# A change to a kernel

A Trainium2 kernel in raw Bass. Each change is traced through the code before it is run; then its result is given, and at the end why.

## The inputs

From the reference program:

~~~python
kernel_name = 'mk_conv_preact_d2_conv_nchw32_r4_d6d470'
~~~

The reference program's inputs, by name, type and shape:

~~~text
x: float32 [8, 32, 64, 64]
L0_conv_W_ih_f: float32 [64, 32]
L0_conv_W_hh_f: float32 [64, 16]
L0_conv_b_ih_f: float32 [64]
L0_conv_b_hh_f: float32 [64]
L0_conv_W_ih_b: float32 [64, 32]
L0_conv_W_hh_b: float32 [64, 16]
L0_conv_b_ih_b: float32 [64]
L0_conv_b_hh_b: float32 [64]
L0_conv_W_lin: float32 [32, 32]
L0_conv_b_lin: float32 [32]
L1_conv_conv_w: float32 [32, 32, 3, 3]
L1_conv_conv_b: float32 [32]
L1_conv_offx_dw_w: float32 [32, 1, 3, 3]
L1_conv_offx_dw_b: float32 [32]
L1_conv_offx_bn_g: float32 [32]
L1_conv_offx_bn_b: float32 [32]
L1_conv_offx_pw_w: float32 [9, 32, 1, 1]
L1_conv_offx_pw_b: float32 [9]
L1_conv_offy_dw_w: float32 [32, 1, 3, 3]
L1_conv_offy_dw_b: float32 [32]
L1_conv_offy_bn_g: float32 [32]
L1_conv_offy_bn_b: float32 [32]
L1_conv_offy_pw_w: float32 [9, 32, 1, 1]
L1_conv_offy_pw_b: float32 [9]
L1_conv_dscx_w: float32 [32, 32, 9]
L1_conv_dscy_w: float32 [32, 32, 9]
L1_conv_fus_w: float32 [32, 96, 1, 1]
L1_conv_fus_bn_g: float32 [32]
L1_conv_fus_bn_b: float32 [32]
~~~

## The kernel

This version passes the check below. Parts that the changes do not touch are left out, as marked.

~~~python
import concourse.bass as bass
from concourse import mybir
from contextlib import ExitStack
F32 = mybir.dt.float32
BF16 = mybir.dt.bfloat16
P = 128
Q = 4
C = 32
S = 64
PIX = S * S
L = 2 * PIX
HID = 16
K = 9
SEQ = 2 * S
DQ = Q * HID
GROUP = 4
NG = S // GROUP
ROWS = 8
CH = ROWS * S
NCH = L // CH
PAD = S + 2
PARTS = 3
ONE_ROW = 3 * C + PARTS * K
NROW = ONE_ROW + 2
HROWS = ROWS // 2
SL = HROWS * S
NSEL = Q * 4 + 2
GN_EPS = 1e-5
BN_EPS = 1e-5
GN1, GN2, BN, BNF = range(4)
(V_BLIN, V_CONVB, V_FG, V_FB, V_G1, V_G2) = range(6)
V_DWB, V_BNG, V_BNB, V_PWB = 6, 8, 10, 12
NVEC = 14
def build(nc, x, wx, whh, wlin, gate_bias, gate_ind, cw, fus, dsc, dwd, pw, dm, vec, avg, sel, pos, out):
    ACT = mybir.ActivationFunctionType
    ALU = mybir.AluOpType
    AX = mybir.AxisListType
    ds = bass.ds
    ctx = ExitStack()
    with ctx:
        def sb(name, shape, dt=F32):
            return ctx.enter_context(nc.sbuf_tensor(name, shape, dt))
        def sem(name):
            return ctx.enter_context(nc.semaphore(name))
# ... lines 45 to 61 left out
        psum = ctx.enter_context(nc.psum_tensor("psum", [P, 8 * CH], F32))
        ps = [psum[:, i * CH:(i + 1) * CH] for i in range(8)]
        xv = xs[:, :].rearrange("p (b f t) -> p b f t", b=2, f=S)
        xg = img[:, 0:L].rearrange("p (b f t) -> p b f t", b=2, f=S)
        pad = img[:, :].rearrange("p (b h w) -> p b h w", b=2, h=PAD)
        acc = seq[:, 0:L]
        hall = seq[:, 0:L].rearrange("p (f b t) -> p f b t", f=S, b=2)
        accv = acc.rearrange("p (b h w) -> p b h w", b=2, h=S)
        o = 0
        def region(n):
            nonlocal o
            o += n
            return wide[:, o - n:o]
        wx_s = region(2 * 4 * DQ).rearrange("p (d g m) -> p d g m", d=2, g=4)
        whh_s = region(4 * P).rearrange("p (g m) -> p g m", g=4)
        wlin_s = region(P)
        gb_f = region(2 * P)[0:12, :].rearrange("p (a m) -> p a m", a=2)
        gb_r = region(P)[0:12, :]
        gb_1 = region(P // 2)[0:12, :].bitcast(BF16)
        gb_2 = region(P // 2)[0:12, :].bitcast(BF16)
        gb_f32 = region(P // 2)
        gb_b = gb_f32.bitcast(BF16)
        gi_f32 = region(2 * GROUP * S)
        gi_b = gi_f32.bitcast(BF16)
        cells = region(2 * 5 * S).rearrange("p (b g n) -> p b g n", b=2, g=5)
        prod = region(2 * 2 * S).rearrange("p (b n) -> p b n", b=2)
        tc_ = region(2 * S).rearrange("p (b n) -> p b n", b=2)
        hst = region(2 * GROUP * SEQ).rearrange("p (s n) -> p s n", s=2 * GROUP)
        xst = region(2 * 2 * GROUP * SEQ).rearrange("p (s d f n) -> p s d f n", s=2, d=2, f=GROUP)
        dsc_s = region(2 * K * P)[0:C, :].rearrange("p (a k m) -> p a k m", a=2, k=K)
        f23_s = region(3 * C)[0:C, :].rearrange("p (a m) -> p a m", a=3)
        assert o <= 2 * L
        h_x = wide[:, 0:L]
        h_y = wide[:, L:2 * L]
        hxv = h_x.rearrange("p (b h w) -> p b h w", b=2, h=S)
        hyt = h_y.rearrange("p (b w h) -> p b w h", b=2, w=S)
        def hy_chunk(n, rows=slice(0, P)):
            r0 = n % (NCH // 2) * ROWS
            return hyt[rows, n // (NCH // 2), :, r0:r0 + ROWS]
        o = 0
        wcv = wc[:, :, :].rearrange("p a (k o) -> p a k o", k=K)
        xc = region(2 * SL).rearrange("p (a n) -> p a n", a=2)
        vt = region(2 * 4 * Q * SL).rearrange("p (a k q n) -> p a k q n", a=2, k=4, q=Q)
        v8 = region(2 * 2 * SL).rearrange("p (a q n) -> p a q n", a=2, q=2)
        yt = region(2 * Q * HROWS * P).rearrange("p (a q r m) -> p a q r m", a=2, q=Q, r=HROWS)
        oc = region(SL).bitcast(BF16).rearrange("p (a n) -> p a n", a=2)
        assert o <= 2 * L
        fin = h_y
# ... lines 110 to 117 left out
        ob = [offs[:, a * L:(a + 1) * L] for a in range(2)]
        x_in = [sem(f"x_in{n}") for n in range(4)]; lstm_in = sem("lstm_in"); conv_in = sem("conv_in"); misc_in = sem("misc_in")
        pos_in = sem("pos_in"); dmask_in = sem("dmask_in"); act_turn = sem("act_turn"); stored = sem("stored"); stored_pool = sem("stored_pool")
        mean_in = sem("mean_in"); mean_out = sem("mean_out"); dev_in = sem("dev_in")
        var_out = sem("var_out"); sqrt_in = sem("sqrt_in"); sqrt_out = sem("sqrt_out")
        norm_done = sem("norm_done"); link = sem("link")
        xg_ready = sem("xg_ready"); x1_act = sem("x1_act"); gb_ready = sem("gb_ready"); gb_zero = sem("gb_zero"); halved = sem("halved")
        gates_ready = [sem(f"gates_ready{b}") for b in range(2)]
        sig_ready = [sem(f"sig_ready{b}") for b in range(2)]
        prod_ready = [sem(f"prod_ready{b}") for b in range(2)]
        c_ready = [sem(f"c_ready{b}") for b in range(2)]
        tc_ready = [sem(f"tc_ready{b}") for b in range(2)]
        h_ready = [sem(f"h_ready{b}") for b in range(2)]
        xst_ready = sem("xst_ready"); x_used = sem("x_used")
        hf_stored = sem("hf_stored"); h_stored = sem("h_stored"); h_last = sem("h_last")
        pool_turn = sem("pool_turn")
        lin_ready = sem("lin_ready"); x1_ready = sem("x1_ready")
        fuse_mm = sem("fuse_mm"); zeroed = sem("zeroed"); fuse_ev = sem("fuse_ev"); pool_chain = sem("pool_chain")
        pad_zero = sem("pad_zero"); pad_ready = [sem(f"pad_ready{b}") for b in range(2)]
        conv_mm = sem("conv_mm"); conv_ev = sem("conv_ev"); hx_mm = sem("hx_mm"); hx_ev = sem("hx_ev")
        hy_mm = sem("hy_mm"); hy_ev = sem("hy_ev")
        relu_x = sem("relu_x"); relu_y = sem("relu_y")
        off_mm, part1, rest1, part2, rest2, part3 = ([sem(f"{n}{a}") for a in "xy"]
                                                     for n in ("off_mm", "part1", "rest1", "part2", "rest2", "part3"))
        y8_zero = sem("y8_zero"); y8_half = sem("y8_half"); y8_read = sem("y8_read"); v8_ready = sem("v8_ready")
        xc_ready = sem("xc_ready"); oc_ready = sem("oc_ready"); d_ready = sem("d_ready"); d_read = sem("d_read"); v_ready = sem("v_ready")
        y_ready = sem("y_ready"); y_read = sem("y_read"); y8_ready = sem("y8_ready")
        out_ready = sem("out_ready"); out_read = sem("out_read"); fin_relu = sem("fin_relu"); fin_ready = sem("fin_ready")
        def pad_rows(b, row, dy, dx, n):
            return pad[:, b, ds(row + dy, n), dx:dx + S]
        def stream_gates(b, j):
            c0 = (4 * (j // GROUP) + 2 * b) * CH
            return psum[:, c0:c0 + 2 * CH].rearrange("p (g f t) -> p g f t", g=4, f=GROUP)[:, :, j % GROUP]
        UNROLL = 2 * GROUP
        HATS = 9
        def hat_tile(par, i):
            return v8[:, par, :, :] if i == 8 else vt[:, par, i // 2, 2 * (i % 2):2 * (i % 2) + 2, :]
        USES, Y8_USE = 10, 0
        def use_bank(par, u):
            return ps[(0, 2, 1)[u % 3] if par == 0 else (2, 0, 1)[u % 3]]
        def use_free(par, u):
            return (-2, 0, -1)[u] if u < 3 else u - 2
        def hat_use(i):
            return i if i < Y8_USE else i + 1
        Y_BANK, O_BANK = (3, 4, 5, 6), 7
        PAIRS = 5
        NORM_BANK = 7
        PLACES = {0: 0, 2: 1, 1: 2}
        TURN = (0, 2, 1)
# ... lines 167 to 173 left out
        X_PLACE = {n: i for jobs in CONV_ROUNDS for i, (j, n) in enumerate(jobs) if j == 1}
        def conv_bank(m, i):
            return ps[4 * (m % 2) + i]
        ROUNDS = 4
        RC = NCH // ROUNDS
        FUSED_AT = K * C
        BY_ACT = tuple(range(1, NCH, 3))
        def by_act(n):
            return sum(1 for m in BY_ACT if m <= n)
        def by_dve(n):
            return n + 1 - by_act(n)
        block = ctx.enter_context(nc.Block())
        def load_x(queue, n, qs):
            b, rows = n // 2, slice((n % 2) * S // 2, (n % 2 + 1) * S // 2)
            for q in qs:
                queue.dma_start(xv[C * q:C * q + C, b, rows], x[2 * q + b, :, rows, :]).then_inc(x_in[n], 16)
        def store_out(queue, c, qs, landed):
            b, h0 = c // 4, 16 * (c % 4)
            for q in qs:
                queue.dma_start(out[2 * q + b, :, h0:h0 + 16, :],
                                fin.rearrange("p (b h w) -> p b h w", b=2, h=S)[C * q:C * q + C, b, h0:h0 + 16]
                                ).then_inc(landed, 16)
        @block.sync
        def _(sp):
            for n in range(4):
                load_x(sp, n, (0, 1))
            sp.dma_start(wx_s, wx).then_inc(lstm_in, 16)
            sp.dma_start(whh_s, whh).then_inc(lstm_in, 16)
            sp.dma_start(wlin_s, wlin).then_inc(lstm_in, 16)
            sp.wait_ge(lin_ready, NCH)
            sp.dma_start(dmask, dm.bitcast(BF16)).then_inc(dmask_in, 16)
            sp.wait_ge(conv_ev, NCH)
            sp.wait_ge(norm_done, BN + 1)
            for a in range(2):
                sp.dma_start(ob[a][ONE_ROW + 1:ONE_ROW + 2, :], pos.bitcast(BF16)).then_inc(pos_in, 16)
            for c in range(8):
                sp.wait_ge(fin_ready, c + 1)
                store_out(sp, c, (0, 1), stored)
            sp.wait_ge(stored, 16 * 8 * 2)
        @block.gpsimd
        def _(pool):
            chain = [0]
            def step(ins):
                chain[0] += 1
                ins.then_inc(pool_chain, 1)
                pool.wait_ge(pool_chain, chain[0])
            nc.gpsimd.memset(gi_f32, 0.0)
            nc.gpsimd.memset(gb_f32, 0.0).then_inc(gb_zero, 1)
            nc.gpsimd.memset(y8[:, :, :, :, :], 0.0).then_inc(y8_zero, 1)
            nc.gpsimd.memset(cells, 0.0)
            nc.gpsimd.memset(hst, 0.0).then_inc(zeroed, 1)
            nc.gpsimd.nop().then_inc(h_stored, 2)
            def stage_x(rows, rows_b, par):
                nc.gpsimd.tensor_copy(xst[:, par, 0].rearrange("p f (b t) -> p f b t", b=2),
                                      xg[:, :, rows, :].rearrange("p b f t -> p f b t"))
                nc.gpsimd.tensor_copy(xst[:, par, 1, ::-1].rearrange("p f (b t) -> p f b t", b=2),
                                      xg[:, :, rows_b, :].rearrange("p b f t -> p f b t")).then_inc(xst_ready, 1)
            def store_h(rows, rows_b, par, count, stores, staged):
                for b in range(2):
                    pool.wait_ge(h_ready[b], count)
                pool.wait_ge(xst_ready, staged)
                pool.sem_inc(pool_turn, 1)
                tile = hst[:, par * GROUP:(par + 1) * GROUP]
                nc.gpsimd.tensor_copy(hall[0:DQ, rows].rearrange("p f b t -> p f (b t)"), tile[0:DQ]).then_inc(hf_stored, 1)
                pool.wait_ge(hf_stored, stores)
                pool.sem_inc(pool_turn, 1)
                nc.gpsimd.tensor_copy(hall[DQ:P, rows_b].rearrange("p f b t -> p f (b t)"), tile[DQ:P, ::-1]
                                      ).then_inc(h_stored, 1)
            def halve(w, by):
                return nc.gpsimd.tensor_scalar(w, w, by, 1.0, ALU.mult, ALU.mult)
            pool.wait_ge(lstm_in, 16 * 5)
            pool.sem_inc(pool_turn, 1)
            halve(wx_s[:, :, 1:4, :], 0.5)
            halve(whh_s[:, 0, :], 0.5)
            halve(whh_s[:, 1:4, :], 0.25)
            halve(wlin_s, 0.5).then_inc(halved, 1)
            pool.wait_ge(xst_ready, 1)
            stage_x(ds(GROUP, GROUP), ds(S - 2 * GROUP, GROUP), 1)
            with pool.Fori(0, NG // 2 - 1) as it:
                for par in range(2):
                    pool.wait_ge(x_used, it * 2 + (par + 1))
                    pool.wait_ge(h_stored, it * 2 + (par + 2))
                    pool.sem_inc(pool_turn, 1)
                    stage_x(ds(it * (2 * GROUP) + (par + 2) * GROUP, GROUP),
                            ds(it * (-2 * GROUP) + (S - (par + 3) * GROUP), GROUP), par)
                    store_h(ds(it * (2 * GROUP) + par * GROUP, GROUP),
                            ds(it * (-2 * GROUP) + (S - (par + 1) * GROUP), GROUP), par,
                            it * (2 * GROUP) + ((par + 1) * GROUP + 1), it * 2 + (par + 1), it * 2 + (par + 3))
            store_h(ds(S - 2 * GROUP, GROUP), ds(GROUP, GROUP), 0, S - GROUP + 1, NG - 1, NG)
            pool.wait_ge(h_stored, 2 + NG - 1)
            pool.wait_ge(x_used, NG)
            nc.gpsimd.memset(pad[:, :, 0:PAD:PAD - 1, :], 0.0).then_inc(pad_zero, 1)
            nc.gpsimd.memset(pad[:, :, 1:1 + S, 0:PAD:PAD - 1], 0.0).then_inc(pad_zero, 1)
            for a in range(2):
                pool.wait_ge(off_mm[a], 2 * ROUNDS)
            def last_hat(par):
                nc.gpsimd.tensor_scalar(v8[:, par], v8[:, par], 1.0, 1.0, ALU.min, ALU.subtract).then_inc(v8_ready, 1)
            def chunk(a, b, r, g, fresh):
                for par in range(2):
                    if not fresh:
                        pool.wait_ge(d_ready, r * (2 * HATS) + (2 * HATS * g + HATS * par - HATS))
                    r4 = ds(r * ROWS + (1 + HROWS * par), HROWS)
                    src = pad[:, b, r4, 1:1 + S] if a == 0 else pad[:, b, 1:1 + S, r4].rearrange("p h w -> p w h")
                    nc.gpsimd.tensor_copy(oc[0:NROW, par, :], offs[0:NROW, ds(r * CH + (a * L + b * PIX + par * SL), SL)]
                                          ).then_inc(oc_ready, 1)
                    if not fresh:
                        pool.wait_ge(d_read, r * (2 * USES) + (2 * USES * g + USES * par - USES))
                    nc.gpsimd.tensor_copy(xc[:, par, :].rearrange("p (r n) -> p r n", r=HROWS), src).then_inc(xc_ready, 1)
                    if not fresh:
                        last_hat(par)
            pool.wait_ge(pos_in, 32)
            for a in range(2):
                pool.wait_ge(part3[a], 2 * ROUNDS)
            for a in range(2):
                for b in range(2):
# ... lines 289 to 291 left out
                    if g0 == NCH:
                        pool.wait_ge(y_ready, Q * 2 * NCH)
                        step(nc.gpsimd.tensor_copy(wc[:, 0, :], wc[:, 1, :]))
                    with pool.Fori(1 if g0 == 0 else 0, 8) as r:
                        chunk(a, b, r, g0, False)
            for par in range(2):
                pool.wait_ge(d_read, 2 * 2 * NCH * USES + USES * par - USES)
                last_hat(par)
            for c in range(8):
                pool.wait_ge(fin_ready, c + 1)
                store_out(pool, c, (2, 3), stored_pool)
            pool.wait_ge(stored_pool, 16 * 8 * 2)
        @block.scalar
        def _(act):
# ... lines 306 to 312 left out
            def norm_sqrt(i, n):
                act.wait_ge(sqrt_in, i + 1)
                nc.scalar.activation(nt[:, 3, 0:n], nt[:, 2, 0:n], ACT.Sqrt).then_inc(sqrt_out, 1)
            norm_sqrt(GN1, 2)
            act.wait_ge(norm_done, GN1 + 1)
            nc.scalar.activation(xg[:, 1], xv[:, 1], ACT.Identity, bias=coef[:, GN1, 1, 1:2],
                                 scale=coef[:, GN1, 0, 1:2]).then_inc(xg_ready, 1)
            act.dma_start(dsc_s, dsc).then_inc(conv_in, 16)
            act.dma_start(f23_s[:, 0:3, :], fus[1]).then_inc(conv_in, 16)
# ... lines 322 to 325 left out
            act.dma_start(sels[:, :, :], sel.bitcast(BF16)).then_inc(conv_in, 16)
            def gate_functions(b, j, count):
                act.wait_ge(gates_ready[b], count)
                nc.scalar.activation(cells[:, b, 0:4, :], stream_gates(b, j), ACT.Tanh).then_inc(sig_ready[b], 1)
            def cell_tanh(b, count):
                act.wait_ge(c_ready[b], count)
                nc.scalar.activation(tc_[:, b], cells[:, b, 4, :], ACT.Tanh, scale=0.5).then_inc(tc_ready[b], 1)
            def act_step(j, count):
                for b in range(2):
                    gate_functions(b, j, count)
                    cell_tanh(b, count)
# ... lines 337 to 362 left out
                    def evacuate(own, at):
                        src = conv_bank(m, i)[at, :]
                        if j == 2:
                            to, src = hy_chunk(n, own), src.rearrange("p (h w) -> p w h", h=ROWS)
                        else:
                            to = acc[own, n * CH:(n + 1) * CH]
                        return nc.scalar.activation(to, src, ACT.Identity, bias=bias[at, 0:1])
# ... lines 370 to 378 left out
            def relu_y_round(rd):
                v = h_y[:, rd * RC * CH:(rd + 1) * RC * CH]
                nc.scalar.activation(v, v, ACT.Relu, bias=coef[:, BN, 1, 1:2], scale=coef[:, BN, 0, 1:2]
                                     ).then_inc(relu_y, 1)
            def parts_x(rd):
                for ready, done in ((off_mm[0], part1[0]), (rest1[0], part2[0]), (rest2[0], part3[0])):
                    for n in range(2):
                        act.wait_ge(ready, 2 * rd + n + 1)
                        nc.scalar.activation(ob[0][0:ONE_ROW + 1, (RC * rd + 2 * n) * CH:(RC * rd + 2 * n + 2) * CH],
                                             psum[0:ONE_ROW + 1, 2 * n * CH:(2 * n + 2) * CH], ACT.Identity,
                                             bias=vecs[0:ONE_ROW + 1, V_PWB:V_PWB + 1]).then_inc(done, 1)
                    if done is part1[0] and rd + 1 < ROUNDS:
                        relu_y_round(rd + 1)
# ... lines 392 to 412 left out
        def _(dve):
            chain = [0]
            def step(ins):
                chain[0] += 1
                ins.then_inc(link, 1)
                dve.wait_ge(link, chain[0])
            def norm(i, n, eps, gamma, beta):
# ... lines 420 to 430 left out
                dve.wait_ge(var_out, i + 1)
                v.tensor_scalar(t[2], gv, float(eps), None, ALU.add).then_inc(sqrt_in, 1)
                dve.wait_ge(sqrt_out, i + 1)
                step(v.reciprocal(t[4], t[3]))
# ... lines 435 to 437 left out
                step(v.tensor_tensor(sc, t[4], t[5], ALU.mult))
                if gamma is not None:
                    step(v.tensor_tensor(sc, sc, gamma, ALU.mult))
                step(v.tensor_tensor(t[7], t[6], sc, ALU.mult))
                if beta is None:
                    ins = v.tensor_scalar(sh, t[7], -1.0, None, ALU.mult)
                else:
                    ins = v.tensor_tensor(sh, beta, t[7], ALU.subtract)
                ins.then_inc(norm_done, 1)
                dve.wait_ge(norm_done, i + 1)
            def stats_of(src, b, lo=0, hi=NCH // 2):
                for r in range(lo, hi):
                    n = b * (NCH // 2) + r
                    last = nc.vector.bn_stats(stats[:, n, :], src(b, r))
                return last
            def aggregate(n):
                for j in range(n):
                    k = NCH // n
                    last = nc.vector.bn_aggr(mv[:, j, :], stats[:, j * k:(j + 1) * k, :])
                step(last)
# ... lines 458 to 463 left out
            dve.wait_ge(misc_in, 32)
            norm(GN1, 2, GN_EPS, None, None)
            nc.vector.tensor_scalar(xg[:, 0], xv[:, 0], coef[:, GN1, 0, 0:1], coef[:, GN1, 1, 0:1],
                                    ALU.mult, ALU.add).then_inc(xg_ready, 1)
            dve.wait_ge(lstm_in, 16 * 5)
            dve.wait_ge(gb_zero, 1)
            step(nc.vector.tensor_tensor(gb_r, gb_f[:, 0, :], gb_f[:, 1, :], ALU.add))
            step(nc.vector.tensor_copy(gb_1, gb_r))
            step(nc.vector.scalar_tensor_tensor(gb_r, gb_1, vecs[0:12, V_G1:V_G1 + 1], gb_r, ALU.mult, ALU.add))
            step(nc.vector.tensor_copy(gb_2, gb_r))
            nc.vector.scalar_tensor_tensor(gb_b[0:12, :], gb_2, vecs[0:12, V_G2:V_G2 + 1], gb_r,
                                           ALU.mult, ALU.add).then_inc(gb_ready, 1)
            dve.wait_ge(xg_ready, 2)
            nc.vector.tensor_copy(xst[:, 0, 0].rearrange("p f (b t) -> p f b t", b=2),
                                  xg[:, :, 0:GROUP, :].rearrange("p b f t -> p f b t"))
            nc.vector.tensor_copy(xst[:, 0, 1, ::-1].rearrange("p f (b t) -> p f b t", b=2),
                                  xg[:, :, S - GROUP:S, :].rearrange("p b f t -> p f b t")).then_inc(xst_ready, 1)
            dve.wait_ge(zeroed, 1)
            for b in range(2):
                nc.vector.nop().then_inc(h_ready[b], 1)
            def cell(b, count):
                dve.wait_ge(sig_ready[b], count)
                nc.vector.scalar_tensor_tensor(prod[:, b].rearrange("p (g n) -> p g n", g=2), cells[:, b, 1:3, :], 1.0,
                                               cells[:, b, 0:5:4, :], ALU.add, ALU.mult).then_inc(prod_ready[b], 1)
                dve.wait_ge(prod_ready[b], count)
                nc.vector.scalar_tensor_tensor(cells[:, b, 4, :], prod[:, b, S:2 * S], 0.5, prod[:, b, 0:S],
                                               ALU.mult, ALU.add).then_inc(c_ready[b], 1)
            def hidden(b, j, count, group=None):
                if group is not None:
                    dve.wait_ge(h_stored, group)
                dve.wait_ge(tc_ready[b], count)
                nc.vector.scalar_tensor_tensor(hst[:, j, b * S:(b + 1) * S], cells[:, b, 3, :], 1.0, tc_[:, b],
                                               ALU.add, ALU.mult).then_inc(h_ready[b], 1)
            def dve_step(j, count, group):
                for b in range(2):
                    cell(b, count)
                    hidden(b, j, count, group if b == 0 and j % GROUP == 0 else None)
            with dve.Fori(0, S // UNROLL) as it:
                for st in range(UNROLL):
                    dve_step(st, it * UNROLL + (st + 1), it * 2 + (st // GROUP + 1))
            for b in range(2):
                dve.wait_ge(h_ready[b], S + 1)
            tile = hst[:, GROUP:2 * GROUP]
            nc.vector.tensor_copy(hall[0:DQ, S - GROUP:S].rearrange("p f b t -> p f (b t)"), tile[0:DQ])
            nc.vector.tensor_copy(hall[DQ:P, 0:GROUP].rearrange("p f b t -> p f (b t)"), tile[DQ:P, ::-1]
                                  ).then_inc(h_last, 1)
            def stats_x1(c):
                dve.wait_ge(x1_ready, 2 * by_dve(2 * c + 1))
                dve.wait_ge(x1_act, by_act(2 * c + 1))
                for b in range(2):
                    last = nc.vector.bn_stats(stats[:, b * (NCH // 2) + c, :], flat(xs)(b, c))
                return last
            for n in range(NCH):
                if n not in BY_ACT:
                    dve.wait_ge(lin_ready, n + 1)
                    for b in range(2):
# ... lines 520 to 526 left out
            aggregate(2)
            norm(GN2, 2, GN_EPS, None, None)
            dve.wait_ge(pad_zero, 2)
            nc.vector.tensor_scalar(pad[:, 0, 1:1 + S, 1:1 + S], xv[:, 0], coef[:, GN2, 0, 0:1],
                                    coef[:, GN2, 1, 0:1], ALU.mult, ALU.add).then_inc(pad_ready[0], 1)
            for m, jobs in enumerate(CONV_ROUNDS):
                for i, (j, n) in enumerate(jobs):
                    if j == 1:
                        v = h_x[:, n * CH:(n + 1) * CH]
                        dve.wait_ge(hx_mm, n + 1)
                        nc.vector.tensor_scalar(v, conv_bank(m, i)[:, :], vecs[:, V_DWB:V_DWB + 1], None, ALU.add
                                                ).then_inc(hx_ev, 1)
                for j, n in jobs:
# ... lines 540 to 550 left out
            def relu_round(rd):
                v = h_x[:, rd * RC * CH:(rd + 1) * RC * CH]
                step(nc.vector.tensor_scalar(v, v, coef[:, BN, 0, 0:1], coef[:, BN, 1, 0:1], ALU.mult, ALU.add))
                nc.vector.tensor_scalar(v, v, 0.0, None, ALU.max).then_inc(relu_x, 1)
            def parts_y(rd):
                for ready, done in ((off_mm[1], part1[1]), (rest1[1], part2[1]), (rest2[1], part3[1])):
                    for n in range(2):
                        dve.wait_ge(ready, 2 * rd + n + 1)
                        nc.vector.tensor_scalar(ob[1][0:ONE_ROW + 1, (RC * rd + 2 * n) * CH:(RC * rd + 2 * n + 2) * CH],
                                                psum[0:ONE_ROW + 1, (RC + 2 * n) * CH:(RC + 2 * n + 2) * CH],
                                                vecs[0:ONE_ROW + 1, V_PWB + 1:V_PWB + 2], None, ALU.add).then_inc(done, 1)
                    if done is part1[1] and rd + 1 < ROUNDS:
                        relu_round(rd + 1)
            relu_round(0)
            for rd in range(ROUNDS):
                parts_y(rd)
            nc.vector.nop().then_inc(out_read, 2)
            def hats(r, g, par, between=None):
                for k in range(PAIRS - 1):
                    if k == 0:
# ... lines 571 to 577 left out
                    nc.vector.tensor_scalar(v, v, 1.0, 1.0, ALU.min, ALU.subtract).then_inc(v_ready, 1)
                    if k == 2 and between is not None:
                        gather(*between)
            def evac_y(r, g, par, q):
                dve.wait_ge(y_ready, r * (2 * Q) + (g * 2 * Q + par * Q + q + 2))
                nc.vector.tensor_copy(yt[:, par, q:q + 2], psum[:, Y_BANK[q] * CH:(Y_BANK[q] + 2) * CH].rearrange(
                    "p (q r m) -> p q r m", q=2, r=HROWS)).then_inc(y_read, 1)
            def gather(a, b, r, par, count, before=None):
                dve.wait_ge(out_ready, count)
                if before is not None:
                    dve.wait_ge(out_read, count + 1)
                r4, o = ds(r * ROWS + HROWS * par, HROWS), ps[O_BANK][:, 0:SL]
                v = accv[:, b, r4, :] if a == 0 else accv[:, b, :, r4]
                o = o.rearrange("p (r n) -> p r n" if a == 0 else "p (r n) -> p n r", r=HROWS)
                nc.vector.tensor_tensor(v, o, v, ALU.add).then_inc(out_read, 1)
                if before is not None:
                    column_stats(*before)
            def column_stats(b, r):
                return nc.vector.bn_stats(stats_y[:, ds(r + b * (NCH // 2), 1), :].rearrange("p o s -> p (o s)"),
                                          accv[:, b, :, ds(r * ROWS, ROWS)])
            dve.wait_ge(part3[0], 2 * ROUNDS)
            dve.wait_ge(y8_zero, 1)
            for a in range(2):
                for b in range(2):
                    g0 = a * NCH + b * 8
                    def chunk(r, rprev, ahead):
                        if ahead:
                            before = (a, b, rprev, 1, r * 2 + 2 * g0)
                        elif g0:
                            last = (g0 // 8 - 1) % 2
                            before = ((g0 // 8 - 1) // 2, last, 7, 1, 2 * g0)
                        else:
                            before = None
                        hats(r, g0, 0, before)
                        hats(r, g0, 1, (a, b, r, 0, r * 2 + (2 * g0 + 1),
                                        None if a == 0 else (b, rprev) if ahead else (0, 7) if b == 1 else None))
                    chunk(0, None, False)
                    with dve.Fori(1, 8) as r:
                        chunk(r, r - 1, True)
            gather(1, 1, 7, 1, 2 * 2 * NCH)
# ... lines 618 to 621 left out
            for c in range(8):
                v = ds(c * (L // 8), L // 8)
                dve.wait_ge(fin_relu, c + 1)
                nc.vector.tensor_tensor(fin[:, v], fin[:, v], xs[:, v], ALU.add).then_inc(fin_ready, 1)
        @block.tensor
        def _(pe):
            mm = nc.tensor.matmul
            def norm_mm(i, n):
                m = avgs[:, 0 if i <= GN2 else 1, :]
                pe.wait_ge(mean_in, i + 1)
                mm(ps[NORM_BANK][:, 0:n], m, nt[:, 0, 0:n], start=True, stop=True).then_inc(mean_out, 1)
                pe.wait_ge(dev_in, i + 1)
                mm(ps[NORM_BANK][:, 8:8 + n], m, nt[:, 1, 0:n], start=True, stop=True).then_inc(var_out, 1)
            pe.wait_ge(misc_in, 32)
            norm_mm(GN1, 2)
            def gates_x(b, g, par, group):
                bank = ps[4 * par + 2 * b + g // 2]
                if b == 0 and g == 0:
                    pe.wait_ge(xst_ready, group)
                if g % 2 == 0:
                    for d in range(2):
                        mm(bank[DQ * d:DQ * d + DQ, :], gb_b[:, DQ * d:DQ * d + DQ],
                           gi_b[:, g * GROUP * S:(g + 2) * GROUP * S], start=True, stop=False)
                for d in range(2):
                    last = mm(bank[DQ * d:DQ * d + DQ, (g % 2) * GROUP * S:(g % 2 + 1) * GROUP * S], wx_s[:, d, g, :],
                              xst[:, par, d, :, b * S:(b + 1) * S], start=False, stop=(g % 2 == 1))
                if b == 1 and g == 3:
                    last.then_inc(x_used, 1)
            def gates_h(b, j, count):
                pe.wait_ge(h_ready[b], count)
                gates = stream_gates(b, j)
                for g in range(4):
                    for d in range(2):
                        half = slice(DQ * d, DQ * d + DQ)
                        last = mm(gates[half, g], whh_s[:, g, half],
                                  hst[:, (j - 1) % UNROLL, b * S:(b + 1) * S], start=False, stop=True,
                                  skip_group_check=True)
                last.then_inc(gates_ready[b], 1)
            pe.wait_ge(lstm_in, 16 * 5)
            pe.wait_ge(gb_ready, 1)
            pe.wait_ge(halved, 1)
            for b in range(2):
                for g in range(4):
                    gates_x(b, g, 0, 1)
            def pe_step(j, count, group):
                for b in range(2):
                    gates_h(b, j, count)
                    if group is not None:
                        gates_x(b, j % GROUP, 1 - j // GROUP, group)
            for st in range(UNROLL):
                pe_step(st, st + 1, st // GROUP + 2)
            with pe.Fori(1, NG // 2 - 1) as it:
                for st in range(UNROLL):
                    pe_step(st, it * UNROLL + (st + 1), it * 2 + (st // GROUP + 2))
            FUSED = (2, 3, 0)
            def fuse(t):
                at = FUSED_AT if t == K - 1 else (t % 4) * P
                mm(ps[FUSED[t // 4]][:, at:at + P], cw_s[:, t, :], fus_s, start=(t % 4 == 0 and t < K - 1), stop=(t % 4 == 3))
                if t == K - 1:
                    mm(ps[1][:, K * C:K * C + 1], fus_s, vecs[:, V_CONVB:V_CONVB + 1], start=False, stop=False)
                for a in range(2):
                    last = mm(ps[a][:, t * C:(t + 1) * C], dsc_s[:, a, t, :], f23_s[:, a, :], start=(t == 0), stop=(t == K - 1))
                    if t == K - 1:
                        last.then_inc(fuse_mm, 1)
            for st in range(GROUP):
                pe_step(st, S - UNROLL + st + 1, NG)
            pe.wait_ge(conv_in, 16 * 7)
            taps = 0
            for st in range(GROUP, UNROLL):
                for b in range(2):
                    gates_h(b, st, S - UNROLL + st + 1)
                    if (st, b) != (GROUP, 0):
                        fuse(taps)
                        taps += 1
            while taps < K:
                fuse(taps)
                taps += 1
            pe.wait_ge(h_stored, 2 + NG - 1)
            pe.wait_ge(h_last, 1)
            for n in range(NCH):
                if n >= 3:
                    pe.wait_ge(x1_ready, 2 * by_dve(n - 3))
                    pe.wait_ge(x1_act, by_act(n - 3))
                last = mm(ps[4 + n % 3], wlin_s, seq[:, n * 4 * SEQ:(n + 1) * 4 * SEQ], start=True, stop=n not in BY_ACT)
                if n in BY_ACT:
                    last = mm(ps[4 + n % 3], avgs[:, 2, :], xv[:, :, 4 * n:4 * n + 4, :].rearrange("p b f t -> p f b t"),
                              start=False, stop=True)
                last.then_inc(lin_ready, 1)
            norm_mm(GN2, 2)
# ... lines 711 to 714 left out
            for m, jobs in enumerate(CONV_ROUNDS):
# ... lines 716 to 721 left out
                for t in range(K):
                    for i, (j, n) in enumerate(jobs):
                        b, r0 = n // (NCH // 2), n % (NCH // 2) * ROWS
                        for q in range(Q):
                            rows, to = slice(C * q, C * q + C), (q + i) % Q
                            w = cwf[rows, t, rows] if j == 0 else dwd_s[rows, j - 1, t, :]
                            last = mm(conv_bank(m, i)[C * to:C * to + C, :], w,
                                      pad[rows, b, r0 + t // 3:r0 + t // 3 + ROWS, t % 3:t % 3 + S],
                                      start=(t == 0), stop=(t == K - 1))
                        if t == K - 1:
# ... lines 732 to 735 left out
            for rd in range(ROUNDS):
# ... lines 737 to 739 left out
                for n in range(RC):
# ... lines 741 to 744 left out
                    for a in range(2):
                        for q in range(Q):
                            at = (q + (X_PLACE[b * NCH // 2 + n0 + n] if a == 0 else PLACES[2])) % Q
                            rows = slice(C * at, C * at + C)
                            rhs = (hxv if a == 0 else hyt)[rows, b, r0, :]
                            last = mm(ps[RC * a + n][C * q:C * q + C, :], pws[rows, a, :], rhs, start=True, stop=True)
                        if n % 2 == 1:
                            last.then_inc(off_mm[a], 1)
                for m, (ready, done) in enumerate(((part1, rest1), (part2, rest2))):
                    for n in range(RC):
                        for a in range(2):
                            if n % 2 == 0:
                                pe.wait_ge(ready[a], 2 * rd + n // 2 + 1)
                            last = mm(ps[RC * a + n][0:ONE_ROW + 1, :], dmask[:, m, :],
                                      ob[a][0:ONE_ROW + 1, (RC * rd + n) * CH:(RC * rd + n + 1) * CH],
                                      start=False, stop=True, skip_group_check=True)
                            if n % 2 == 1:
                                last.then_inc(done[a], 1)
            COLUMN_TILES = [slice(C * j, C * j + C) for j in range(4)]
            def free_bank(s, slots, par, u):
                if not (isinstance(s, int) and (s + slots) * USES + use_free(par, u) <= 0):
                    pe.wait_ge(d_read, s * USES + (slots * USES + use_free(par, u)))
            def dist(s, slots, par, i):
                free_bank(s, slots, par, hat_use(i))
                if hat_use(i) == Y8_USE + 3:
                    pe.wait_ge(y8_read, s + (slots + 1))
                bank = use_bank(par, hat_use(i))
                for e in range(2):
                    k = 4 * Q + e if i == 8 else 4 * (2 * (i % 2) + e) + i // 2
                    for c in COLUMN_TILES:
                        last = mm(bank[c, e * SL:(e + 1) * SL], sels[:, k, c], oc[0:NROW, par, :],
                                  start=(e == 0), stop=(e == 1))
                last.then_inc(d_ready, 1)
# ... lines 778 to 782 left out
                def ninth(tiles, r8):
                    for q, e in tiles:
                        c, at = slice(C * q, C * q + C), (2 * r8 + q // 2) * C
                        last = mm(use_bank(par, Y8_USE)[S * e:S * e + S, at:at + C], xc[c, par, r8 * S:(r8 + 1) * S],
                                  wcv[c, 0, 8, :], start=(r8 == 0 and tiles == first), stop=True, skip_group_check=True)
                    if r8 == HROWS - 1:
                        last.then_inc(y8_half if tiles == first else y8_ready, 1)
                def eight(tiles, r):
                    for q, e in tiles:
                        c = slice(C * q, C * q + C)
                        last = mm(ps[Y_BANK[q]][S * e:S * e + S, r * P:(r + 1) * P], xc[c, par, r * S:(r + 1) * S],
                                  wcv[c, 0, e:8:2, :], start=(r == 0), stop=(r == HROWS - 1))
                        done[q] += 1
                        if done[q] == 2 * HROWS:
                            last.then_inc(y_ready, 1)
# ... lines 798 to 816 left out
            GROUPS = HROWS * 5
            GROUPS_AFTER = (0, 2, 2, 3, 2, 3, 2, 3, 3, 0)
            def product(s, slots, par, group):
                k, r = group // HROWS, group % HROWS
                if group == 0:
# ... lines 822 to 837 left out
            def copies(s, slots):
                pe.wait_ge(xc_ready, s + (slots + 1))
                pe.wait_ge(oc_ready, s + (slots + 1))
            def uses(s, slots, par, us, ahead):
                for u in us:
                    if u == USES - 1 and ahead:
                        copies(s, slots + 2)
                    if u != Y8_USE:
                        dist(s, slots + 1, 1 - par, u - 1)
                    g0 = sum(GROUPS_AFTER[:u])
                    for group in range(g0, g0 + GROUPS_AFTER[u]):
                        product(s, slots, par, group)
            SPLIT = 4
            def head(s, slots, par):
                project(s, slots + 1, 1 - par)
                uses(s, slots, par, range(SPLIT), True)
            def tail(s, slots, par, ahead=True):
                uses(s, slots, par, range(SPLIT, USES), ahead)
# ... lines 856 to 874 left out
def layout(inputs):
# ... lines 876 to 957 left out
    pos = np.tile(np.arange(S), L // S)[None].astype(f)
# ... lines 959 to 961 left out
def kernel(**inputs):
# ... lines 963 to 968 left out
    for name, a in layout(inputs).items():
        a = _np.ascontiguousarray(a)
        arrays[f"in_{name}_dram"] = a
        args[name] = nc.dram_tensor(f"in_{name}_dram", a.shape, _mybir.dt.from_np(a.dtype), kind="ExternalInput").ap()
    args["fus"] = (args["fus"], args.pop("f23"))
    out = nc.dram_tensor("out_0_dram", (2 * Q, C, S, S), _mybir.dt.float32, kind="ExternalOutput").ap()
# ... lines 975 to 978 left out
~~~

## The check

Each version is built for the chip and then run in the instruction-level simulator with its race detector on. The run must end, and the outputs must be finite and agree with the reference within bounds. A version can fail by a data race, a semaphore race, a deadlock, NaN or inf, wrong values, a read of memory that it has not written, or a refusal by the build. The simulator fills memory that was never written with NaN and refuses most reads of bytes that still belong to an earlier tile. The race detector takes semaphore waits and drains, with what follows from them, as order. Queue order serves between TensorE's matmuls and transposes, except in the row-tile case below; on another engine it does not order a compute instruction's write after an earlier compute instruction's read, whatever the distance. It also counts as data races, when nothing orders them, two engines on one PSUM bank and 32-partition quadrant, reads included; two matmuls from different row tiles of one tiling mode into one bank and quadrant; and two Pool instructions in which different Q7 cores both read or both write the same 16 partitions, the cores being counted from each operand's start partition. A wait on an engine's compute instruction covers its earlier compute instructions. Most reads of SBUF or PSUM bytes last written under another tensor's name are refused, padding included.

## Change 1, to the kernel above

~~~diff
--- before.py
+++ after.py
@@ -87,7 +87,7 @@
         prod = region(2 * 2 * S).rearrange("p (b n) -> p b n", b=2)
         tc_ = region(2 * S).rearrange("p (b n) -> p b n", b=2)
         hst = region(2 * GROUP * SEQ).rearrange("p (s n) -> p s n", s=2 * GROUP)
-        xst = region(2 * 2 * GROUP * SEQ).rearrange("p (s d f n) -> p s d f n", s=2, d=2, f=GROUP)
+        xst = region(2 * 2 * GROUP * SEQ).rearrange("p (s d b f t) -> p s d b f t", s=2, d=2, b=2, f=GROUP)
         dsc_s = region(2 * K * P)[0:C, :].rearrange("p (a k m) -> p a k m", a=2, k=K)
         f23_s = region(3 * C)[0:C, :].rearrange("p (a m) -> p a m", a=3)
         assert o <= 2 * L
@@ -129,7 +129,7 @@
         tc_ready = [sem(f"tc_ready{b}") for b in range(2)]
         h_ready = [sem(f"h_ready{b}") for b in range(2)]
         xst_ready = sem("xst_ready"); x_used = sem("x_used")
-        hf_stored = sem("hf_stored"); h_stored = sem("h_stored"); h_last = sem("h_last")
+        h_stored = sem("h_stored"); h_last = sem("h_last")
         pool_turn = sem("pool_turn")
         lin_ready = sem("lin_ready"); x1_ready = sem("x1_ready")
         fuse_mm = sem("fuse_mm"); zeroed = sem("zeroed"); fuse_ev = sem("fuse_ev"); pool_chain = sem("pool_chain")
@@ -149,6 +149,7 @@
             c0 = (4 * (j // GROUP) + 2 * b) * CH
             return psum[:, c0:c0 + 2 * CH].rearrange("p (g f t) -> p g f t", g=4, f=GROUP)[:, :, j % GROUP]
         UNROLL = 2 * GROUP
+        STORE = 16 * (1 + GROUP)
         HATS = 9
         def hat_tile(par, i):
             return v8[:, par, :, :] if i == 8 else vt[:, par, i // 2, 2 * (i % 2):2 * (i % 2) + 2, :]
@@ -200,6 +201,23 @@
             sp.dma_start(wx_s, wx).then_inc(lstm_in, 16)
             sp.dma_start(whh_s, whh).then_inc(lstm_in, 16)
             sp.dma_start(wlin_s, wlin).then_inc(lstm_in, 16)
+            def stage_x(group):
+                for d, f0 in ((0, group * GROUP), (1, S - (group + 1) * GROUP)):
+                    sp.dma_start(xst[:, group % 2, d], xg[:, :, f0:f0 + GROUP, :]).then_inc(xst_ready, 16)
+            def store_h(group):
+                f0, tile = group * GROUP, hst[:, group % 2 * GROUP:(group % 2 + 1) * GROUP]
+                for b in range(2):
+                    sp.wait_ge(h_ready[b], (group + 1) * GROUP + 1)
+                sp.dma_start(hall[0:DQ, f0:f0 + GROUP].rearrange("p f b t -> p f (b t)"), tile[0:DQ]).then_inc(h_stored, 16)
+                for j in range(GROUP):
+                    sp.dma_start(hall[DQ:P, S - 1 - f0 - j].rearrange("p b t -> p (b t)"), tile[DQ:P, j]).then_inc(h_stored, 16)
+            sp.wait_ge(xg_ready, 2)
+            stage_x(1)
+            for group in range(NG - 1):
+                if group + 2 < NG:
+                    sp.wait_ge(x_used, group + 1)
+                    stage_x(group + 2)
+                store_h(group)
             sp.wait_ge(lin_ready, NCH)
             sp.dma_start(dmask, dm.bitcast(BF16)).then_inc(dmask_in, 16)
             sp.wait_ge(conv_ev, NCH)
@@ -222,23 +240,7 @@
             nc.gpsimd.memset(y8[:, :, :, :, :], 0.0).then_inc(y8_zero, 1)
             nc.gpsimd.memset(cells, 0.0)
             nc.gpsimd.memset(hst, 0.0).then_inc(zeroed, 1)
-            nc.gpsimd.nop().then_inc(h_stored, 2)
-            def stage_x(rows, rows_b, par):
-                nc.gpsimd.tensor_copy(xst[:, par, 0].rearrange("p f (b t) -> p f b t", b=2),
-                                      xg[:, :, rows, :].rearrange("p b f t -> p f b t"))
-                nc.gpsimd.tensor_copy(xst[:, par, 1, ::-1].rearrange("p f (b t) -> p f b t", b=2),
-                                      xg[:, :, rows_b, :].rearrange("p b f t -> p f b t")).then_inc(xst_ready, 1)
-            def store_h(rows, rows_b, par, count, stores, staged):
-                for b in range(2):
-                    pool.wait_ge(h_ready[b], count)
-                pool.wait_ge(xst_ready, staged)
-                pool.sem_inc(pool_turn, 1)
-                tile = hst[:, par * GROUP:(par + 1) * GROUP]
-                nc.gpsimd.tensor_copy(hall[0:DQ, rows].rearrange("p f b t -> p f (b t)"), tile[0:DQ]).then_inc(hf_stored, 1)
-                pool.wait_ge(hf_stored, stores)
-                pool.sem_inc(pool_turn, 1)
-                nc.gpsimd.tensor_copy(hall[DQ:P, rows_b].rearrange("p f b t -> p f (b t)"), tile[DQ:P, ::-1]
-                                      ).then_inc(h_stored, 1)
+            nc.gpsimd.nop().then_inc(h_stored, 2 * STORE)
             def halve(w, by):
                 return nc.gpsimd.tensor_scalar(w, w, by, 1.0, ALU.mult, ALU.mult)
             pool.wait_ge(lstm_in, 16 * 5)
@@ -247,20 +249,6 @@
             halve(whh_s[:, 0, :], 0.5)
             halve(whh_s[:, 1:4, :], 0.25)
             halve(wlin_s, 0.5).then_inc(halved, 1)
-            pool.wait_ge(xst_ready, 1)
-            stage_x(ds(GROUP, GROUP), ds(S - 2 * GROUP, GROUP), 1)
-            with pool.Fori(0, NG // 2 - 1) as it:
-                for par in range(2):
-                    pool.wait_ge(x_used, it * 2 + (par + 1))
-                    pool.wait_ge(h_stored, it * 2 + (par + 2))
-                    pool.sem_inc(pool_turn, 1)
-                    stage_x(ds(it * (2 * GROUP) + (par + 2) * GROUP, GROUP),
-                            ds(it * (-2 * GROUP) + (S - (par + 3) * GROUP), GROUP), par)
-                    store_h(ds(it * (2 * GROUP) + par * GROUP, GROUP),
-                            ds(it * (-2 * GROUP) + (S - (par + 1) * GROUP), GROUP), par,
-                            it * (2 * GROUP) + ((par + 1) * GROUP + 1), it * 2 + (par + 1), it * 2 + (par + 3))
-            store_h(ds(S - 2 * GROUP, GROUP), ds(GROUP, GROUP), 0, S - GROUP + 1, NG - 1, NG)
-            pool.wait_ge(h_stored, 2 + NG - 1)
             pool.wait_ge(x_used, NG)
             nc.gpsimd.memset(pad[:, :, 0:PAD:PAD - 1, :], 0.0).then_inc(pad_zero, 1)
             nc.gpsimd.memset(pad[:, :, 1:1 + S, 0:PAD:PAD - 1], 0.0).then_inc(pad_zero, 1)
@@ -474,10 +462,8 @@
             nc.vector.scalar_tensor_tensor(gb_b[0:12, :], gb_2, vecs[0:12, V_G2:V_G2 + 1], gb_r,
                                            ALU.mult, ALU.add).then_inc(gb_ready, 1)
             dve.wait_ge(xg_ready, 2)
-            nc.vector.tensor_copy(xst[:, 0, 0].rearrange("p f (b t) -> p f b t", b=2),
-                                  xg[:, :, 0:GROUP, :].rearrange("p b f t -> p f b t"))
-            nc.vector.tensor_copy(xst[:, 0, 1, ::-1].rearrange("p f (b t) -> p f b t", b=2),
-                                  xg[:, :, S - GROUP:S, :].rearrange("p b f t -> p f b t")).then_inc(xst_ready, 1)
+            nc.vector.tensor_copy(xst[:, 0, 0], xg[:, :, 0:GROUP, :])
+            nc.vector.tensor_copy(xst[:, 0, 1], xg[:, :, S - GROUP:S, :]).then_inc(xst_ready, 32)
             dve.wait_ge(zeroed, 1)
             for b in range(2):
                 nc.vector.nop().then_inc(h_ready[b], 1)
@@ -500,7 +486,7 @@
                     hidden(b, j, count, group if b == 0 and j % GROUP == 0 else None)
             with dve.Fori(0, S // UNROLL) as it:
                 for st in range(UNROLL):
-                    dve_step(st, it * UNROLL + (st + 1), it * 2 + (st // GROUP + 1))
+                    dve_step(st, it * UNROLL + (st + 1), it * (2 * STORE) + (st // GROUP + 1) * STORE)
             for b in range(2):
                 dve.wait_ge(h_ready[b], S + 1)
             tile = hst[:, GROUP:2 * GROUP]
@@ -637,14 +623,14 @@
             def gates_x(b, g, par, group):
                 bank = ps[4 * par + 2 * b + g // 2]
                 if b == 0 and g == 0:
-                    pe.wait_ge(xst_ready, group)
+                    pe.wait_ge(xst_ready, group * 32)
                 if g % 2 == 0:
                     for d in range(2):
                         mm(bank[DQ * d:DQ * d + DQ, :], gb_b[:, DQ * d:DQ * d + DQ],
                            gi_b[:, g * GROUP * S:(g + 2) * GROUP * S], start=True, stop=False)
                 for d in range(2):
                     last = mm(bank[DQ * d:DQ * d + DQ, (g % 2) * GROUP * S:(g % 2 + 1) * GROUP * S], wx_s[:, d, g, :],
-                              xst[:, par, d, :, b * S:(b + 1) * S], start=False, stop=(g % 2 == 1))
+                              xst[:, par, d, b, ::1 - 2 * d, :], start=False, stop=(g % 2 == 1))
                 if b == 1 and g == 3:
                     last.then_inc(x_used, 1)
             def gates_h(b, j, count):
@@ -696,7 +682,7 @@
             while taps < K:
                 fuse(taps)
                 taps += 1
-            pe.wait_ge(h_stored, 2 + NG - 1)
+            pe.wait_ge(h_stored, (2 + NG - 1) * STORE)
             pe.wait_ge(h_last, 1)
             for n in range(NCH):
                 if n >= 3:
~~~

### Trace

1. Hunks in order.
   - `xst` is re-viewed as `p s d b f t` (same 2048 columns of `wide`).
   - `hf_stored` is dropped.
   - `STORE = 16 * (1 + GROUP)` = 80 is added.
   - The sync queue gains `stage_x` and `store_h` as DMAs that increment `xst_ready` and `h_stored`.
   - The Pool versions, their loop and their waits go, and the Pool nop now adds `2 * STORE` to `h_stored`.
   - The Vector copies of group 0 are no longer reversed and add 32.
   - `dve_step`, `gates_x` and the last TensorE wait are rescaled, and the moving operand becomes `xst[:, par, d, b, ::1 - 2 * d, :]`.

2. Shapes. The old view had 2·2·4·128 = 2048 columns; the new one has 2·2·2·4·64 = 2048. `xst[:, group % 2, d]` is [128, 2, 4, 64], and `xg[:, :, f0:f0 + GROUP, :]` is the same. The matmul reads 4 × 64 = 256 columns into `GROUP*S` = 256 output columns. A step of -64 elements lies in a free dim, so partitions still come from dim 0. Both SBUF sides of the DMA take partitions from dim 0 too. The shapes agree.

3. Index values, x side. Group 0, d = 1: rows 60..63 lie in natural order, and TensorE reads them backwards: 63, 62, 61, 60. The old code reversed at the write, giving the same sequence. Group 1, d = 1: f0 = 64 - 8 = 56, rows 56..59, as in the old `ds(S - 2 * GROUP, GROUP)`. Group 15: f0 = 0 and 60..63 for d = 0. The values are right.

4. Index values, h side. `store_h(0)` writes `hall[0:64, 0:4]`, then backward rows 63, 62, 61, 60 from tile slots 0..3. The old `tile[DQ:P, ::-1]` into rows 60..63 gives the same pairs. `store_h(14)` has f0 = 56: forward rows 56..59, backward rows 7..4. The Vector tail writes rows 60..63 and 0..3. Every row has one writer.

5. Totals. `h_stored`: the nop gives 160, and 15 groups of 5 DMAs give 15·80 = 1200, sum 1360. TensorE waits for `(2 + NG - 1) * STORE` = 17·80 = 1360, so the last wait needs every increment. `xst_ready`: 32 from Vector plus 15·32 = 512, and the last `gates_x` wait is 16·32 = 512. No final count is short.

6. Can the queue stall? Sync waits `xg_ready` 2, issues `stage_x(1)`, then waits `x_used` 1, which TensorE gives after group 0. Then `store_h(0)` waits `h_ready` ≥ 5, reached after step 3. In the middle, group 7: `x_used` 8, `stage_x(9)`, `h_ready` ≥ 33. Group 1's `gates_x` calls are spread over steps 0..3 and do not need `store_h(0)`. Vector step 8 wants 240, which `store_h(0)` supplies. No cycle appears.

7. Who can meet the first `xst_ready` wait? TensorE does `pe.wait_ge(xst_ready, group * 32)` with group = 1, meaning "Vector has staged group 0 in slot 0". Vector adds 32 at `xst[:, 0, 1]`. Sync adds 16 + 16 from `stage_x(1)`, which fills slot 1. What holds `stage_x(1)` back? Only `sp.wait_ge(xg_ready, 2)`, the same wait Vector passes before its copies. The old Pool code had `pool.wait_ge(xst_ready, 1)` in front of its group 1 staging; that line is removed and nothing takes its place.

8. Does another wait order TensorE after the Vector copies? It waits on `lstm_in`, `gb_ready` and `halved`. `gb_ready` comes from the Vector instruction ahead of `dve.wait_ge(xg_ready, 2)`, thus before the copies. `halved` is Pool's, with no link to them. So 32 may come from two DMAs while Vector is still writing slot 0, and then the matmul reads `xst[:, 0]` unordered. The wait can be satisfied by different increments.

9. Later waits on the same semaphore. Group 1's wait is 64. After group 0 is used, `x_used` = 1 releases `stage_x(2)`, which adds up to 32 more without any wait for `stage_x(1)` to land. 64 can be Vector's 32 plus one DMA of group 1 plus one of group 2. The Trainium skill's DMA page states that completion is not FIFO per issuing engine, and that two DMAs in flight sharing one semaphore can let a wait pass before the earlier has landed. Putting both on the sync queue therefore closes nothing.

10. `h_stored`. Vector step 0 waits 80 and step 4 waits 160, both within the Pool nop's 160. `store_h(0)` needs `h_ready` ≥ 5, hence after Vector passed the wait for 80, which only the nop could supply; its increments may nevertheless reach step 4's wait for 160, where the nop has already made 160, so that one closes. Step 8 waits 240: `store_h(0)` must have read slots 0..3 of `hst` before they are overwritten. `store_h(1)` needs `h_ready` ≥ 9, reached after step 7, ahead of step 8's wait. Its five DMAs can add to the count while `store_h(0)` is outstanding. The old Pool code waited `h_stored` at `it * 2 + (par + 2)` before the next store; that is gone as well. The same ambiguity exists here, with `hst` overwritten under a DMA read as the consequence.

11. Pool's `pad` memset overwrites `xg`. `x_used` = 16 follows TensorE's wait for 512, the full sum, so all `xg` reads by DMA have ended. The dropped `h_stored` wait matters only to `hst` and `seq`, which this memset does not touch. TensorE keeps its own wait for 1360. This removal is safe.

12. Weighing. Arithmetic, layout and final totals hold, and no deadlock shows. Three intermediate waits (`xst_ready` 32, `xst_ready` 64 and later, `h_stored` 240 and later) can be met by increments of the wrong producer. The first met is the 32 wait, where Vector and sync DMAs increment `xst_ready` with no order between them. Data races on `xst` and `hst` are the consequence, so a data race report is the rival reading, but the defect sits in the semaphore counts. The forecast is a semaphore race.

Verdict before the run: it fails with a semaphore race (chance of passing: 4 in 100).

### Result

The version failed with a semaphore race.

~~~text
SemaphoreRace: PE (I-2425) waits for semaphore $137 xst_ready >= 32, which can be met by SP (I-64) (incremented it to 16), DVE (I-1414) (incremented it to 48) and also by DVE (I-1414) (incremented it to 48), SP (I-65) (incremented it to 64): on hardware the wait may pass after either.
~~~

## Trying a fix

Steps 7 and 8 found it: SP's I-64 and I-65 are the `stage_x(1)` DMAs, adding 16 each; DVE's I-1414 adds 32, and PE's I-2425 needs 32. Steps 9 and 10 found the siblings. Each batch needs a wait for every earlier batch on its semaphore.

~~~diff
--- before.py
+++ after.py
@@ -203,8 +203,10 @@
             sp.dma_start(wlin_s, wlin).then_inc(lstm_in, 16)
             def stage_x(group):
+                sp.wait_ge(xst_ready, group * 32)
                 for d, f0 in ((0, group * GROUP), (1, S - (group + 1) * GROUP)):
                     sp.dma_start(xst[:, group % 2, d], xg[:, :, f0:f0 + GROUP, :]).then_inc(xst_ready, 16)
             def store_h(group):
                 f0, tile = group * GROUP, hst[:, group % 2 * GROUP:(group % 2 + 1) * GROUP]
+                sp.wait_ge(h_stored, (group + 2) * STORE)
                 for b in range(2):
                     sp.wait_ge(h_ready[b], (group + 1) * GROUP + 1)
~~~

Before `stage_x(group)` the sum of earlier batches is 32 times `group`; before `store_h(group)` it is 160 + 80 times `group`. Every batch then follows all increments counted by earlier waits. Neither wait needs work that sync has yet to issue: Vector supplies the first 32 and Pool the first 160, so no deadlock is expected. The totals 512 and 1360 stay. A fault hidden in the new DMA path or in left-out lines remains the main risk, and it looks modest. Chance of passing: 88 in 100.

The patched version passed the check.

The pass confirms that the two waits leave no fault the check finds, with totals 512 and 1360 unchanged; it was not run on a chip. The patch cures the fault. It gives up overlap between successive DMA batches on one semaphore, and for `store_h(0)` the added wait is redundant by step 10. The `h_stored` hunk was not tested alone. Separate semaphores per slot would be another place to mend.

## Why change 1 failed

The deciding rule is the check's: an increment that a wait did not count, and that may help to fill its count, must be ordered after the wait, or after the increments that it counted. Before the change `pool.wait_ge(xst_ready, 1)` gave that order to the first staging. The Trainium skill's DMA page supports the rule on the chip, where stale data was observed with a shared semaphore, so a chip can be harmed, depending on timing; not run.

The trace in hindsight. The forecast was right, by the right cause; steps 7 and 8 decided it. Recounted: 32 + 15·32 = 512; 160 + 15·80 = 1360. The failing result settles the 32 wait only. The 64 wait of step 9 and the `h_stored` 240 wait of step 10 are not named by the message, so they are faults by the same rule rather than by a run. The patched version closes both, since each batch on either semaphore waits for the full sum of the batches before it. Steps 7 to 10 rest on printed lines; step 11 also takes `img`, `seq` and `wide` as separate tensors, whose declarations are not printed.

To carry over. When staging or stores move from a compute queue to DMAs that share a counting semaphore across buffer slots, check for each intermediate wait whether every increment that it does not count is ordered after the wait, or after the increments that it counts; increments for another slot, already allowed in flight, may fill the count. For each removed wait, find what else held the next producer back.
